# A change to a kernel

A Trainium2 kernel in raw Bass. Each change is traced through the code before it is run; then its result is given, and at the end why.

## The inputs

The reference program's inputs, by name, type and shape:

~~~text
x: float32 [32, 256, 256]
ctx_1024: float32 [32, 256, 256]
itok_Bx1xSx1_0_63: int32 [32, 1, 256, 1]
L0_attn_Wq: float32 [256, 1024]
L0_attn_Wk: float32 [256, 256]
L0_attn_Wv: float32 [256, 256]
L0_attn_Wo: float32 [1024, 256]
L0_xattn_ln_q_w: float32 [256]
L0_xattn_ln_q_b: float32 [256]
L0_xattn_w_q: float32 [256, 256]
L0_xattn_b_q: float32 [256]
L0_xattn_ln_k_w: float32 [256]
L0_xattn_ln_k_b: float32 [256]
L0_xattn_w_k: float32 [256, 256]
L0_xattn_b_k: float32 [256]
L0_xattn_ln_v_w: float32 [256]
L0_xattn_ln_v_b: float32 [256]
L0_xattn_w_v: float32 [256, 256]
L0_xattn_b_v: float32 [256]
L0_xattn_ln_o_w: float32 [256]
L0_xattn_ln_o_b: float32 [256]
L0_xattn_w_o: float32 [256, 256]
L0_xattn_b_o: float32 [256]
L0_ffn_w_gate: float32 [1024, 256]
L0_ffn_w_up: float32 [1024, 256]
L0_ffn_w_down: float32 [256, 1024]
~~~

## The kernel

This version passes the check below. Parts that the changes do not touch are left out, as marked.

~~~python
from contextlib import ExitStack
import numpy as np
import concourse.bass as bass
from concourse import mybir
ALU = mybir.AluOpType
ACT = mybir.ActivationFunctionType
F32 = mybir.dt.float32
BF16 = mybir.dt.bfloat16
F32R = mybir.dt.float32r
I32 = mybir.dt.int32
AX_X = mybir.AxisListType.X
P = 128
B, L, D = 32, 256, 256
TT = L // P
KT = D // P
H, KV, HD = 16, 4, 64
PAIRS = H // 2
XH, XD = 16, 16
WIN = 64
XT = 4
INNER = 1024
IC = INNER // P
MAGIC = 12582912.0
# ... lines 24 to 29 left out
COUNT = dict(
# ... lines 31 to 39 left out
    quant_x=4, xs_ready=1, xs_tanh=1, xq_shift=1, xq_ready=1, XQ_mm=1, xqT_ready=1, G_mm=4, tanh_ready=4, gate_ready=4, U_mm=4, h_ready=4,
    quant_h=8, hs_ready=2, hq_shift=2, hq_ready=2, HT_mm=2, hqT_ready=2, D_mm=2, y3_ready=2,
    z_st=2, z_mv=2, z_eps=1, z_neg=1, z_rstd=1, z_bias=1, out_ready=1, w_mean=1,
)
BANKS = dict(K=3, V=3, Q=3, kT=4, qT=4, O=4, W=4, T=2, TX=3, G=5, U=6, NX=7, QX=7, QXT=7, KV=7, KXT=7, OX=7, BX=7,
# ... lines 45 to 50 stand in the diff
        (2, 'load_cell'), (3, 'load_vs'), (2, 'load_ctxT'), (3, 'fill_kx'), (2, 'load_xtok'), (2, 'load_ctx'),
        (0, 'load_xT'), (4, 'store'),
# ... lines 53 to 221 left out
TAIL = {
# ... lines 223 to 227 left out
    "pe": [
# ... lines 229 to 233 left out
        (29, 'U', 1), (31, 'T', 6), (30, 'KXT'), (29, 'G', 2), (31, 'T', 7), (31, 'S', 5), (29, 'U', 2), (31, 'O', 1),
        (31, 'T', 8), (29, 'G', 3), (29, 'U', 3), (30, 'QXT'), (31, 'T', 9), (31, 'S', 6), (30, 'SX', 0), (31, 'W', 0),
# ... lines 236 to 249 stand in the diff
        (28, 'D', 1), (28, 'ZS'), (31, 'qT', 1), (31, 'R', 0), (31, 'R', 1), (31, 'S', 1), (31, 'R', 2), (29, 'BX', 0),
        (31, 'Q', 0, 2), (29, 'BX', 1), (29, 'OS'), (30, 'O', 3), (29, 'NO'), (31, 'S', 2), (31, 'Q', 1, 2), (29, 'PO'),
        (29, 'FS'), (30, 'W', 1), (31, 'R', 3), (31, 'R', 4), (31, 'R', 5), (30, 'KV', 0), (29, 'QN'), (31, 'qT', 2),
# ... lines 253 to 285 stand in the diff
        (31, 'R', 1), (31, 'R', 2), (28, 'ZS'), (30, 'CS'), (31, 'Q', 0, 2), (29, 'OS'), (31, 'Q', 1, 2), (29, 'FS'),
# ... lines 287 to 294 stand in the diff
EMPTIED = {
    ("K",): ("rot_prod", 1), ("V",): ("v_ready", 0),
# ... lines 297 to 299 left out
    ("PO",): ("y2_ready", 0), ("XQ",): ("xqT_ready", 0),
}
# ... lines 302 to 307 stand in the diff
EMPTIED.update({("OX", g): ("ox_ready", g) for g in range(2)})
EMPTIED.update({("BX", q): ("o_ready", q) for q in range(TT)})
EMPTIED.update({("G", n): ("gate_ready", n) for n in range(4)})
EMPTIED.update({("U", n): ("h_ready", n) for n in range(4)})
# ... lines 312 to 325 stand in the diff
def build(nc, a, out):
    with ExitStack() as ctx:
        def sb(name, shape, dt=F32):
            return ctx.enter_context(nc.sbuf_tensor(name, shape, dt))
        sem = {name: ctx.enter_context(nc.semaphore(name)) for name in COUNT}
        sem["begun"] = ctx.enter_context(nc.semaphore("begun"))
        first_loaded = [ctx.enter_context(nc.semaphore(f"first{i}_loaded")) for i in range(3)]
        tables_loaded = [ctx.enter_context(nc.semaphore(f"{n}_loaded")) for n in ("rope", "alibi")]
        gb_loaded = ctx.enter_context(nc.semaphore("gb_loaded"))
        w_split = ctx.enter_context(nc.semaphore("w_split"))
        w_rounded = ctx.enter_context(nc.semaphore("w_rounded"))
        crossed_rounded = ctx.enter_context(nc.semaphore("crossed_rounded"))
        w_sums = ctx.enter_context(nc.semaphore("w_sums"))
        later_loaded = [ctx.enter_context(nc.semaphore(f"{n}_loaded")) for n in ("crossed", "wo", "ternary")]
        pool_consts = ctx.enter_context(nc.semaphore("pool_consts"))
        pre_dve = ctx.enter_context(nc.semaphore("pre_dve"))
        waits_passed = ctx.enter_context(nc.semaphore("waits_passed"))
# ... lines 343 to 345 left out
        psum = [ctx.enter_context(nc.psum_tensor(f"bank{i}", [P, 512], F32)) for i in range(8)]
        def at(name, batch, k=0):
            count = batch * COUNT[name] + k + 1
            return (sem[name], count) if count > 0 else (sem["begun"], 1)
# ... lines 350 to 359 left out
        wqx_hi = sb("wqx_hi", [P, KT, D], F32R)
        wqx_lo = sb("wqx_lo", [P, KT, D], F32R)
        wkvx_hi = sb("wkvx_hi", [P, KT, 2 * D], F32R)
        wkvx_lo = sb("wkvx_lo", [P, KT, 2 * D], F32R)
        wox_hi = sb("wox_hi", [P, KT, D], F32R)
        wox_lo = sb("wox_lo", [P, KT, D], F32R)
# ... lines 366 to 409 left out
        yT_hi = sb("yT_hi", [P, KT, L], F32R)
        yT_lo = sb("yT_lo", [P, KT, L], F32R)
        y_bn, c_bn, o_bn, f_bn, z_bn = [sb(f"{n}_bn", [P, TT, 6]) for n in "ycofz"]
        y_mv, c_mv, o_mv, f_mv, z_mv = [sb(f"{n}_mv", [P, TT, 2]) for n in "ycofz"]
        y_var, c_var, o_var, f_var, z_var = [sb(f"{n}_var", [P, 2 * TT]) for n in "ycofz"]
        y_rstd, c_rstd, o_rstd, f_rstd, z_rstd = [sb(f"{n}_rstd", [P, 2 * TT]) for n in "ycofz"]
        y_negm = sb("y_negm", [P, TT])
        qx_tok = sb("qx_tok", [P, TT, D])
        kx_tok = sb("kx_tok", [P, TT, D])
        ctxt = kx_tok
        q_sin = sb("q_sin", [P, TT, D])
        k_sin = sb("k_sin", [P, TT, D])
        qx = sb("qx", [P, KT, L])
        kxT = k_sin
        kx = sb("kx", [P, KT, 4, L])
        vx = sb("vx", [P, TT, XH, 32])
        vs = sb("vs", [P, XH, 32])
        mask = sb("mask", [P, TT, P])
        px = sb("px", [P, 2, 8, P])
        nmx = sb("nmx", [P, 32])
        pTx = sb("pTx", [P, 8, TT, P])
# ... lines 431 to 433 left out
        noT_hi, noT_lo = yT_hi, yT_lo
        y2 = x1
        x2 = sb("x2", [P, TT, D])
        amx = sb("amx", [P, TT])
        ax = sb("ax", [P, 6, TT])
        xshift = q_sin
        xq = sb("xq", [P, TT, D], BF16)
        xqT = sb("xqT", [P, KT, L], BF16)
        hh = sb("hh", [P, TT, INNER])
        hs = sb("hs", [P, 5, TT])
        hq = sb("hq", [P, INNER], BF16)
        hqT = sb("hqT", [P, IC, P], BF16)
        f_bias = sb("f_bias", [P, TT])
# ... lines 447 to 452 stand in the diff
        raw_w = [hh[:].rearrange("p t n -> p (t n)")[:, 0:QKV], px[:].rearrange("p s h n -> p (s h n)")[:, 0:QKV]]
        spare = [t[:].rearrange(p) for t, p in ((hh, "p t n -> p (t n)"), (px, "p s h n -> p (s h n)"))]
# ... lines 455 to 484 left out
        out_dram = out.rearrange("(b t p) d -> b p t d", t=TT, p=P)
# ... lines 486 to 488 left out
        def _(sp):
            def one(ap, b):
                return ap[bass.ds(b, 1)]
            def run(steps):
                for place, (b, *step) in enumerate(steps):
# ... lines 494 to 543 left out
                    elif kind == "load_vs":
                        sp.wait_ge(*at("vx_ready", b, 1))
                        sp.wait_ge(*at("OX_mm", b - 1, 1))
                        sp.dma_start(vs[0:WIN, :, :], vx[WIN:P, 0, :, :]).then_inc(sem["vs_loaded"], 16)
# ... lines 548 to 554 stand in the diff
        def _(pe):
            mm = nc.tensor.matmul
            def transposes(bank, blocks):
                for n, src in enumerate(blocks):
                    last = nc.tensor.transpose(bank[:, n * P:(n + 1) * P], src, ident[:])
                return last
            def transposes16(bank, blocks):
                for n, src in enumerate(blocks):
                    last = nc.tensor.transpose(bank[:].bitcast(BF16)[:, n * P:(n + 1) * P], src, ident16[:])
                return last
            def project(n, t, to, cols):
                parts = ((x_hi, w_hi), (x_lo, w_hi), (x_hi, w_lo))
                for i in range(KT * 3):
# ... lines 568 to 579 stand in the diff
                if n == 1:
                    pe.wait_ge(later_loaded[0], 16 * len(later_loads[0]))
                    pe.wait_ge(pre_dve, P_WIDE)
                    for m, w in enumerate(crossed):
                        for k in range(KT):
                            last = mm(psum[5 + m // 2][:, (m % 2) * D:(m % 2 + 1) * D], bwide[:, m, k, :], w[:, k, :],
# ... lines 586 to 593 left out
                elif n == 3:
                    pe.wait_ge(pre_dve, P_CENTRED)
                    for m in range(2):
                        last = transposes(psum[5 + m], [tok_bias[m][:, t, k * P:(k + 1) * P] for k in range(KT) for t in range(TT)])
                    last.then_inc(pre_pe, 1)
                elif n == 5:
                    pe.wait_ge(w_sums, 3)
                    pe.wait_ge(*freed(sem, 7, order("pe"), place))
                    mm(psum[7][:, 0:3], ones[:], wsum[:], start=True, stop=True).then_inc(pre_pe, 1)
                elif n == 8:
                    pe.wait_ge(pre_dve, PRE_DVE)
# ... lines 605 to 611 stand in the diff
                        pe.wait_ge(wo_split, 2)
                    elif kind == "prep":
# ... lines 614 to 621 stand in the diff
                        pe.wait_ge(*at("x_lo", b))
                        pe.wait_ge(*freed(sem, bank, steps, place))
                        for t in range(TT):
                            last = project(0, t, psum[bank][:, t * 256:(t + 1) * 256], slice(0, 256))
                        last.then_inc(sem["proj_mm"], 1)
                    elif kind == "V":
                        pe.wait_ge(*freed(sem, bank, steps, place))
                        pe.wait_ge(*at("x_lo", b))
                        for t in range(TT):
                            last = project(1, t, psum[bank][:, t * 256:(t + 1) * 256], slice(256, 512))
# ... lines 632 to 683 left out
                    elif kind == "W":
# ... lines 685 to 688 left out
                        for t in range(TT):
                            for i in range(PAIRS // 2 * 3):
                                k, (xs, ws) = i // 3, parts[i % 3]
                                last = mm(psum[bank][:, t * D:(t + 1) * D], xs[:, k, t * P:(t + 1) * P], ws[:, PAIRS // 2 * h + k, :],
                                          start=i == 0, stop=i == PAIRS // 2 * 3 - 1)
                        last.then_inc(sem["W_mm"], 1)
                    elif kind == "NX":
                        pe.wait_ge(*at("y_ready", b))
                        pe.wait_ge(*freed(sem, bank, steps, place))
                        transposes(psum[bank], [y[:, t, k * P:(k + 1) * P] for k in range(KT) for t in range(TT)])\
                            .then_inc(sem["NX_mm"], 1)
# ... lines 700 to 706 stand in the diff
                        transposes(psum[bank], [qx_tok[:, t, k * P:(k + 1) * P] for k in range(KT) for t in range(TT)])\
                            .then_inc(sem["QXT_mm"], 1)
                    elif kind == "KV":
                        t, = args
                        pe.wait_ge(*at("c_lo", b))
                        pe.wait_ge(*freed(sem, bank, steps, place))
                        parts = ((c_hi, wkvx_hi), (c_lo, wkvx_hi), (c_hi, wkvx_lo))
                        for i in range(KT * 3):
                            k, (xs, ws) = i // 3, parts[i % 3]
                            last = mm(psum[bank][:], xs[:, k, t * P:(t + 1) * P], ws[:, k, :], start=i == 0, stop=i == KT * 3 - 1)
# ... lines 717 to 722 left out
                    elif kind == "SX":
                        s, = args
                        g, second = s // 2, s % 2
# ... lines 726 to 744 stand in the diff
                    elif kind == "TX":
                        s, e = args
                        pe.wait_ge(*at("px_exp", b, 2 * s + e))
                        pe.wait_ge(*freed(sem, bank, steps, place))
                        transposes(psum[bank], [px[:, s % 2, 4 * e + h, :] for h in range(4)]).then_inc(sem["TX_mm"], 1)
                    elif kind == "OX":
                        g, = args
                        if g == 0:
                            pe.wait_ge(*at("vx_ready", b, 1))
                            pe.wait_ge(*landed("vs_loaded", b))
                        pe.wait_ge(*at("pTx_ready", b, 4 * g + 3))
                        pe.wait_ge(*freed(sem, bank, steps, place))
                        for e in range(2):
                            for values, tile, lo, hi in ((vx[:, 0, :, :], 0, 0, P), (vs[:], 1, P, P + WIN), (vx[:, 1, :, :], 1, P + WIN, L)):
                                for h in range(4):
                                    last = mm(psum[bank][32 * h:32 * h + 32, e * L + lo:e * L + hi], values[:, 8 * g + 4 * e + h, :],
                                              pTx[:, 4 * e + h, tile, lo - tile * P:hi - tile * P], start=True, stop=True)
                        last.then_inc(sem["OX_mm"], 1)
# ... lines 763 to 767 left out
                    elif kind == "NO":
                        pe.wait_ge(*at("o_ready", b, 1))
                        pe.wait_ge(*freed(sem, bank, steps, place))
                        transposes(psum[bank], [o_tok[:, t, k * P:(k + 1) * P] for k in range(KT) for t in range(TT)])\
                            .then_inc(sem["NO_mm"], 1)
# ... lines 773 to 779 stand in the diff
                        transposes16(psum[bank], [xq[:, t, k * P:(k + 1) * P] for k in range(KT) for t in range(TT)])\
                            .then_inc(sem["XQ_mm"], 1)
                    elif kind == "G":
# ... lines 783 to 787 left out
                        for k in range(KT):
                            last = mm(psum[bank][:], xqT[:, k, t * P:(t + 1) * P], wg16[:, k, c * 512:(c + 1) * 512],
# ... lines 790 to 816 left out
        def _(dve):
# ... lines 818 to 876 left out
            def ternary(m):
# ... lines 878 to 880 left out
                v.tensor_scalar(stage[m], stage[m], MAGIC, 1.0, ALU.subtract, ALU.min).then_inc(pre_dve, 1)
                dve.wait_ge(pre_dve, done + 2)
                v.tensor_scalar((wg16, wu16, wd16)[m][:].rearrange("p k n -> p (k n)"), stage[m], -1.0, None, ALU.max).then_inc(pre_dve, 1)
                dve.wait_ge(pre_dve, done + 3)
# ... lines 885 to 891 stand in the diff
                        for k in range(KT):
                            dve.wait_ge(w_rounded, KT * i + k + 1)
                            v.tensor_tensor(w_lo[:, k, cols], raw_w[k][:, cols], w_hi[:, k, cols].bitcast(F32), ALU.subtract).then_inc(w_split, 1)
# ... lines 895 to 941 left out
                                    .then_inc(sem["s_neg"], 1)
# ... lines 943 to 978 left out
                    elif kind == "QX":
# ... lines 980 to 983 left out
                        for t in range(TT):
# ... lines 985 to 989 left out
                            for i in range(2):
                                ins = v.scalar_tensor_tensor(
# ... lines 992 to 997 stand in the diff
                            .then_inc(sem["qxT_ready"], 1)
                    elif kind == "CS":
                        dve.wait_ge(*landed("ctx_loaded", b))
                        for t in range(TT):
                            v.bn_stats(c_bn[:, t, :], ctxt[:, t, :]).then_inc(sem["c_st"], 1)
# ... lines 1003 to 1038 left out
                    elif kind == "SX":
# ... lines 1040 to 1042 left out
                        dve.wait_ge(*at("SX_mm", b, s))
                        dve.sem_inc(waits_passed, 1)
# ... lines 1045 to 1053 stand in the diff
                        dve.wait_ge(*at("BX_mm", b, q))
                        v.reciprocal(recx[:, q, :], heads[:, :, XD]).then_inc(sem["sx_recip"], 1)
# ... lines 1056 to 1074 left out
                    elif kind == "FS":
                        dve.wait_ge(*at("y2_ready", b))
                        for t in range(TT):
                            v.bn_stats(f_bn[:, t, :], y2[:, t, :]).then_inc(sem["f_st"], 1)
                        dve.wait_ge(*at("f_st", b, 1))
                        dve.sem_inc(waits_passed, 1)
                        for t in range(TT):
# ... lines 1082 to 1088 stand in the diff
                        ins.then_inc(sem["quant_x"], 1)
                        dve.wait_ge(*at("quant_x", b, 1))
                        v.reciprocal(ax[:, 1, :], ax[:, 0, :]).then_inc(sem["quant_x"], 1)
                        for t in range(TT):
                            ins = v.tensor_scalar(ax[:, 3, t:t + 1], ax[:, 0, t:t + 1], 1.0 / 127.0, None, ALU.mult)
                        ins.then_inc(sem["quant_x"], 1)
                        dve.wait_ge(*at("quant_x", b, 2))
                        for t in range(TT):
                            ins = v.tensor_scalar(ax[:, 2, t:t + 1], ax[:, 1, t:t + 1], 127.0, None, ALU.mult)
                        ins.then_inc(sem["xs_ready"], 1)
                        dve.wait_ge(*at("tanh_ready", b - 1, 3))
                        dve.wait_ge(*at("quant_x", b, 3))
                        for t in range(TT):
                            v.tensor_scalar(ax[:, 5, t:t + 1], ax[:, 3, t:t + 1], ax[:, 3, t:t + 1], wk1[:, 1:2], ALU.mult, ALU.mult)
# ... lines 1103 to 1108 stand in the diff
                        v.tensor_scalar(xq[:], xshift[:], MAGIC, 127.0, ALU.subtract, ALU.min).then_inc(sem["xq_ready"], 1)
                    elif kind == "XQ":
# ... lines 1111 to 1113 left out
                    elif kind == "U":
                        n, = args
# ... lines 1116 to 1122 stand in the diff
                        v.tensor_tensor(part, part, bank[:], ALU.mult).then_inc(sem["h_ready"], 1)
                    elif kind == "HS":
                        t, = args
                        dve.wait_ge(*at("h_ready", b, 2 * t + 1))
                        v.tensor_reduce(hs[:, 0, t:t + 1], hh[:, t, :], AX_X, ALU.max, apply_absolute_value=True).then_inc(sem["quant_h"], 1)
                        dve.wait_ge(*at("quant_h", b, 4 * t))
                        v.tensor_scalar(hs[:, 1, t:t + 1], hs[:, 0, t:t + 1], ax[:, 5, t:t + 1], EPS, ALU.mult, ALU.max).then_inc(sem["quant_h"], 1)
                        dve.wait_ge(*at("quant_h", b, 4 * t + 1))
                        v.reciprocal(hs[:, 2, t:t + 1], hs[:, 1, t:t + 1]).then_inc(sem["quant_h"], 1)
# ... lines 1132 to 1137 stand in the diff
                        dve.wait_ge(*at("HT_mm", b, t - 1))
                        v.tensor_scalar(hq[:], hh[:, t, :], MAGIC, 127.0, ALU.subtract, ALU.min).then_inc(sem["hq_ready"], 1)
# ... lines 1140 to 1142 left out
                        v.tensor_scalar(hqT[:], bank[:].bitcast(BF16).rearrange("p (k n) -> p k n", k=IC),
                                        -128.0, None, ALU.max).then_inc(sem["hqT_ready"], 1)
# ... lines 1145 to 1156 stand in the diff
                            v.bn_aggr(z_mv[:, t, :], z_bn[:, t, :]).then_inc(sem["z_mv"], 1)
            dve.wait_ge(pool_consts, POOL_CONSTS)
            run(order("dve"))
        @block.scalar
        def _(act):
# ... lines 1162 to 1168 stand in the diff
                        act.wait_ge(first_loaded[i], 16 * KT)
                        for k in range(KT):
# ... lines 1171 to 1206 left out
                        ins.then_inc(sem["x2_ready"], 1)
# ... lines 1208 to 1211 left out
                        ins.then_inc(sem["out_ready"], 1)
# ... lines 1213 to 1251 left out
                        nc.scalar.copy(yT_hi[:], bank[:].rearrange("p (k n) -> p k n", k=KT)).then_inc(sem["yT_hi"], 1)
                    elif kind == "NO":
                        act.wait_ge(*at("NO_mm", b))
                        nc.scalar.copy(noT_hi[:], bank[:].rearrange("p (k n) -> p k n", k=KT)).then_inc(sem["noT_hi"], 1)
# ... lines 1256 to 1267 left out
                            .then_inc(sem["pTx_ready"], 1)
# ... lines 1269 to 1286 left out
        def _(pool):
            g = nc.gpsimd
            def run(steps):
                for place, (b, *step) in enumerate(steps):
# ... lines 1291 to 1344 left out
                        g.tensor_tensor(qx_tok[:], qx_tok[:], q_sin[:], ALU.add).then_inc(sem["qx_rot"], 1)
# ... lines 1346 to 1354 left out
                    elif kind == "OS":
                        pool.wait_ge(*at("o_mv", b, 1))
                        pool.sem_inc(waits_passed, 1)
                        g.tensor_scalar(o_var[:, 0:TT], o_mv[:, :, 1], EPS, None, ALU.add).then_inc(sem["o_eps"], 1)
                        pool.wait_ge(*at("o_eps", b))
                        g.tensor_tensor(o_rstd[:, 0:TT], o_var[:, 0:TT], minus_half[:, 0:TT], ALU.pow).then_inc(sem["o_rstd"], 1)
                    elif kind == "FS":
# ... lines 1362 to 1373 stand in the diff
                        pool.sem_inc(waits_passed, 1)
                        for t in range(TT):
                            ins = g.tensor_scalar(xshift[:, t, :], x2[:, t, :], ax[:, 2, t:t + 1], MAGIC, ALU.mult, ALU.add)
                        ins.then_inc(sem["xq_shift"], 1)
                    elif kind == "HS":
                        t, = args
                        pool.wait_ge(*at("hs_ready", b, t))
                        pool.sem_inc(waits_passed, 1)
                        g.tensor_scalar(hh[:, t, :], hh[:, t, :], hs[:, 3, t:t + 1], MAGIC, ALU.mult, ALU.add).then_inc(sem["hq_shift"], 1)
                    elif kind == "ZS":
# ... lines 1384 to 1395 stand in the diff
            g.memset(vx[:], 0.0).then_inc(pool_consts, 1)
# ... lines 1397 to 1451 left out
~~~

## The check

Each version is built for the chip and then run in the instruction-level simulator with its race detector on. The run must end, and the outputs must be finite and agree with the reference within bounds. A version can fail by a data race, a semaphore race, a deadlock, NaN or inf, wrong values, a read of memory that it has not written, or a refusal by the build. The simulator fills memory that was never written with NaN and refuses most reads of bytes that still belong to an earlier tile. The race detector takes semaphore waits and drains, with what follows from them, as order. Queue order serves between TensorE's matmuls and transposes, except in the row-tile case below; on another engine it does not order a compute instruction's write after an earlier compute instruction's read, whatever the distance. It also counts as data races, when nothing orders them, two engines on one PSUM bank and 32-partition quadrant, reads included; two matmuls from different row tiles of one tiling mode into one bank and quadrant; and two Pool instructions in which different Q7 cores both read or both write the same 16 partitions, the cores being counted from each operand's start partition. A wait on an engine's compute instruction covers its earlier compute instructions. Most reads of SBUF or PSUM bytes last written under another tensor's name are refused, padding included.

## Change 1, to the kernel above

~~~diff
--- before.py
+++ after.py
@@ -45,6 +45,11 @@
              NO=7, PO=7, XQ=7, HT=7, D=7)
 SCORES = (0, 1)
 XSCORES = (5, 6)
+LAST_BANKS = {("KV", 0): 0, ("KV", 1): 1, ("KXT",): 0, ("NX",): 4, ("QX",): 2, ("QXT",): 4, ("OX", 0): 2, ("OX", 1): 2, ("BX", 0): 0, ("BX", 1): 1,
+              ("NO",): 2, ("PO",): 4, ("HT", 0): 7, ("HT", 1): 4, ("D", 0): 2, ("D", 1): 3}
+LAST_BANKS.update({("TX", s, e): 3 + e for s in range(4) for e in range(2)})
+LAST_BANKS.update({(kind, n): (5, 6, 0, 1)[2 * (n % 2) + (kind == "U")] for kind in "GU" for n in range(4)})
+LAST_XSCORES = (0, 1)
 RAW = 8
 BODY = {
     "sp": [
@@ -236,14 +241,17 @@
         (31, 'T', 10), (30, 'TX', 0, 0), (30, 'SX', 1), (30, 'TX', 0, 1), (31, 'T', 11), (31, 'S', 7), (30, 'TX', 1, 0),
         (30, 'SX', 2), (31, 'O', 2), (30, 'TX', 1, 1), (29, 'HT', 0), (30, 'SX', 3), (30, 'OX', 0), (30, 'TX', 2, 0),
         (31, 'T', 12), (29, 'D', 0), (30, 'TX', 2, 1), (29, 'HT', 1), (30, 'TX', 3, 0), (29, 'D', 1), (30, 'TX', 3, 1),
-        (30, 'OX', 1), (31, 'T', 13), (30, 'BX', 0), (31, 'T', 14), (30, 'BX', 1), (31, 'T', 15), (30, 'NO'),
-        (31, 'O', 3), (30, 'PO'), (31, 'fill', 0, 6), (31, 'KV', 0), (31, 'fill', 0, 10), (31, 'KV', 1), (31, 'W', 1), (30, 'XQ'), (31, 'fill', 0, 4), (31, 'NX'), (30, 'G', 0),
-        (30, 'U', 0), (31, 'QX'), (30, 'G', 1), (30, 'U', 1), (31, 'fill', 0, 8), (31, 'KXT'), (31, 'fill', 0, 8), (31, 'QXT'), (30, 'fill', 0, 4), (30, 'G', 2), (30, 'U', 2),
-        (30, 'G', 3), (30, 'U', 3), (31, 'fill', 0, 11), (31, 'SX', 0), (31, 'fill', 0, 14), (31, 'SX', 1), (31, 'fill', 0, 4), (31, 'TX', 0, 0), (31, 'TX', 0, 1), (30, 'HT', 0),
-        (31, 'SX', 2), (31, 'fill', 0, 4), (31, 'TX', 1, 0), (31, 'TX', 1, 1), (31, 'SX', 3), (31, 'OX', 0), (31, 'TX', 2, 0), (30, 'D', 0),
-        (31, 'TX', 2, 1), (30, 'HT', 1), (31, 'TX', 3, 0), (30, 'D', 1), (31, 'fill', 0, 6), (31, 'TX', 3, 1), (31, 'fill', 0, 3), (31, 'OX', 1), (31, 'fill', 0, 4), (31, 'BX', 0),
-        (31, 'fill', 0, 4), (31, 'BX', 1), (31, 'fill', 0, 5), (31, 'NO'), (31, 'fill', 0, 9), (31, 'PO'), (31, 'fill', 0, 64), (31, 'XQ'), (31, 'fill', 0, 2), (31, 'G', 0), (31, 'U', 0), (31, 'fill', 0, 8), (31, 'G', 1), (31, 'U', 1),
-        (31, 'fill', 0, 8), (31, 'G', 2), (31, 'U', 2), (31, 'fill', 0, 12), (31, 'G', 3), (31, 'U', 3), (31, 'fill', 0, 16), (31, 'HT', 0), (31, 'fill', 0, 9), (31, 'D', 0), (31, 'fill', 0, 8), (31, 'HT', 1), (31, 'fill', 0, 8), (31, 'D', 1),
+        (30, 'OX', 1), (31, 'KV', 0), (31, 'T', 13), (30, 'BX', 0), (31, 'T', 14), (31, 'KV', 1), (30, 'BX', 1),
+        (31, 'T', 15), (30, 'NO'), (31, 'O', 3), (30, 'PO'), (31, 'KXT'), (31, 'W', 1), (31, 'fill', 3, 5), (30, 'XQ'),
+        (31, 'NX'), (31, 'fill', 3, 6), (30, 'G', 0), (30, 'U', 0), (31, 'QX'), (30, 'G', 1), (31, 'fill', 3, 12),
+        (31, 'QXT'), (30, 'U', 1), (31, 'fill', 3, 3), (31, 'SX', 0), (31, 'fill', 2, 12), (31, 'SX', 1), (31, 'TX', 0, 0),
+        (31, 'TX', 0, 1), (30, 'G', 2), (30, 'U', 2), (31, 'SX', 2), (31, 'TX', 1, 0), (31, 'TX', 1, 1), (30, 'G', 3),
+        (30, 'U', 3), (31, 'SX', 3), (31, 'OX', 0), (31, 'TX', 2, 0), (31, 'TX', 2, 1), (31, 'fill', 7, 4), (31, 'TX', 3, 0),
+        (31, 'TX', 3, 1), (31, 'OX', 1), (30, 'HT', 0), (31, 'BX', 0), (31, 'BX', 1), (31, 'fill', 5, 4), (31, 'NO'),
+        (30, 'D', 0), (30, 'HT', 1), (31, 'PO'), (30, 'D', 1), (31, 'fill', 5, 42), (31, 'XQ'), (31, 'fill', 3, 2),
+        (31, 'G', 0), (31, 'U', 0), (31, 'G', 1), (31, 'U', 1), (31, 'fill', 3, 8), (31, 'G', 2), (31, 'U', 2),
+        (31, 'fill', 3, 8), (31, 'G', 3), (31, 'U', 3), (31, 'fill', 3, 16), (31, 'HT', 0), (31, 'fill', 3, 8), (31, 'D', 0),
+        (31, 'fill', 3, 8), (31, 'HT', 1), (31, 'fill', 5, 4), (31, 'D', 1),
     ],
     "dve": [
         (29, 'SX', 3), (30, 'CS'), (28, 'D', 0), (30, 'R', 15), (31, 'kT'), (28, 'HT', 1), (31, 'S', 0), (30, 'mask'),
@@ -253,33 +261,32 @@
         (29, 'QC'), (30, 'KV', 1), (31, 'S', 3), (31, 'R', 6), (29, 'XQ'), (30, 'YS'), (31, 'O', 0), (30, 'NX'),
         (31, 'R', 7), (31, 'S', 4), (29, 'U', 0), (30, 'QX'), (29, 'U', 1), (31, 'qT', 3), (30, 'KXT'), (31, 'R', 8),
         (31, 'R', 9), (29, 'HS', 0), (29, 'U', 2), (31, 'S', 5), (30, 'QXT'), (29, 'U', 3), (31, 'O', 1), (31, 'S', 6),
-        (31, 'R', 10), (31, 'R', 11), (31, 'R', 12), (30, 'SX', 0), (31, 'W', 0), (29, 'HS', 1), (30, 'SX', 1),
-        (31, 'S', 7), (29, 'HC', 0), (30, 'SX', 2), (29, 'HT', 0), (29, 'HC', 1), (31, 'R', 13), (31, 'R', 14),
-        (31, 'R', 15), (30, 'SX', 3), (31, 'CS'), (29, 'D', 0), (29, 'HT', 1), (29, 'D', 1), (29, 'ZS'), (31, 'mask'),
-        (31, 'O', 2), (30, 'BX', 0), (30, 'BX', 1), (30, 'OS'), (30, 'NO'), (31, 'O', 3), (30, 'PO'), (30, 'FS'),
-        (31, 'KV', 0), (30, 'QN'), (31, 'KV', 1), (30, 'QC'), (31, 'W', 1), (30, 'XQ'), (31, 'YS'), (31, 'NX'),
-        (30, 'U', 0), (31, 'QX'), (30, 'U', 1), (31, 'KXT'), (30, 'HS', 0), (30, 'U', 2), (31, 'QXT'), (30, 'U', 3),
-        (30, 'HS', 1), (31, 'SX', 0), (30, 'HC', 0), (31, 'SX', 1), (30, 'HT', 0), (30, 'HC', 1), (31, 'SX', 2),
-        (31, 'SX', 3), (30, 'D', 0), (30, 'HT', 1), (30, 'D', 1), (30, 'ZS'), (31, 'BX', 0), (31, 'BX', 1), (31, 'OS'),
-        (31, 'NO'), (31, 'PO'), (31, 'FS'), (31, 'QN'), (31, 'QC'), (31, 'XQ'), (31, 'U', 0), (31, 'U', 1), (31, 'HS', 0),
-        (31, 'U', 2), (31, 'U', 3), (31, 'HC', 0), (31, 'HS', 1), (31, 'HT', 0), (31, 'HC', 1), (31, 'D', 0),
-        (31, 'HT', 1), (31, 'D', 1), (31, 'ZS'),
+        (31, 'R', 10), (31, 'R', 11), (31, 'R', 12), (30, 'SX', 0), (31, 'W', 0), (29, 'HS', 1), (30, 'SX', 1), (31, 'S', 7),
+        (29, 'HC', 0), (30, 'SX', 2), (29, 'HT', 0), (29, 'HC', 1), (31, 'R', 13), (31, 'R', 14), (31, 'R', 15),
+        (30, 'SX', 3), (31, 'CS'), (29, 'D', 0), (29, 'HT', 1), (29, 'D', 1), (29, 'ZS'), (31, 'mask'), (31, 'O', 2),
+        (31, 'KV', 0), (30, 'BX', 0), (30, 'BX', 1), (31, 'KV', 1), (30, 'OS'), (30, 'NO'), (31, 'O', 3), (30, 'PO'),
+        (30, 'FS'), (31, 'KXT'), (30, 'QN'), (30, 'QC'), (31, 'W', 1), (31, 'YS'), (30, 'XQ'), (31, 'NX'), (30, 'U', 0),
+        (31, 'QX'), (31, 'QXT'), (30, 'U', 1), (31, 'SX', 0), (30, 'HS', 0), (31, 'SX', 1), (31, 'TX', 0, 1), (30, 'U', 2),
+        (31, 'SX', 2), (31, 'TX', 1, 1), (30, 'U', 3), (31, 'SX', 3), (31, 'TX', 2, 1), (30, 'HC', 0), (30, 'HS', 1),
+        (31, 'TX', 3, 1), (30, 'HT', 0), (31, 'BX', 0), (31, 'BX', 1), (31, 'OS'), (30, 'HC', 1), (31, 'NO'), (30, 'D', 0),
+        (30, 'HT', 1), (31, 'PO'), (31, 'FS'), (30, 'D', 1), (30, 'ZS'), (31, 'X2'), (31, 'QN'), (31, 'QC'), (31, 'XQ'),
+        (31, 'U', 0), (31, 'U', 1), (31, 'HS', 0), (31, 'U', 2), (31, 'U', 3), (31, 'HC', 0), (31, 'HS', 1), (31, 'HT', 0),
+        (31, 'HC', 1), (31, 'D', 0), (31, 'HT', 1), (31, 'D', 1), (31, 'ZS'), (31, 'out'),
     ],
     "act": [
         (29, 'TX', 1, 1), (29, 'SX', 2), (29, 'OX', 0), (29, 'TX', 2, 0), (30, 'T', 13), (31, 'kT'), (29, 'TX', 2, 1),
         (29, 'SX', 3), (29, 'TX', 3, 0), (30, 'T', 14), (31, 'qT', 1), (29, 'TX', 3, 1), (31, 'S', 0), (29, 'OX', 1),
-        (30, 'T', 15), (31, 'S', 1), (31, 'Q', 0, 2), (30, 'O', 3), (31, 'T', 0), (28, 'out'), (29, 'NO'),
-        (31, 'Q', 1, 2), (31, 'T', 1), (31, 'S', 2), (29, 'X2'), (31, 'qT', 2), (31, 'V'), (31, 'T', 2), (31, 'T', 3),
-        (31, 'S', 3), (31, 'O', 0), (31, 'T', 4), (30, 'NX'), (29, 'G', 0), (31, 'T', 5), (31, 'S', 4), (29, 'G', 1),
-        (31, 'qT', 3), (31, 'T', 6), (31, 'C'), (29, 'G', 2), (31, 'T', 7), (31, 'O', 1), (31, 'T', 8), (29, 'G', 3),
-        (31, 'S', 5), (31, 'T', 9), (31, 'S', 6), (30, 'SX', 0), (30, 'TX', 0, 0), (31, 'T', 10), (30, 'TX', 0, 1),
-        (30, 'SX', 1), (31, 'T', 11), (30, 'TX', 1, 0), (31, 'S', 7), (30, 'TX', 1, 1), (30, 'SX', 2), (30, 'OX', 0),
-        (30, 'TX', 2, 0), (30, 'SX', 3), (30, 'TX', 2, 1), (30, 'TX', 3, 0), (30, 'TX', 3, 1), (31, 'O', 2),
-        (31, 'T', 12), (30, 'OX', 1), (31, 'T', 13), (31, 'T', 14), (31, 'T', 15), (30, 'NO'), (31, 'O', 3), (29, 'out'),
-        (30, 'X2'), (31, 'NX'), (30, 'G', 0), (30, 'G', 1), (30, 'G', 2), (30, 'G', 3), (31, 'SX', 0), (31, 'TX', 0, 0),
-        (31, 'TX', 0, 1), (31, 'SX', 1), (31, 'TX', 1, 0), (31, 'TX', 1, 1), (31, 'SX', 2), (31, 'OX', 0),
-        (31, 'TX', 2, 0), (31, 'SX', 3), (31, 'TX', 2, 1), (31, 'TX', 3, 0), (31, 'TX', 3, 1), (31, 'OX', 1), (31, 'NO'),
-        (30, 'out'), (31, 'X2'), (31, 'G', 0), (31, 'G', 1), (31, 'G', 2), (31, 'G', 3), (31, 'out'),
+        (30, 'T', 15), (31, 'S', 1), (31, 'Q', 0, 2), (30, 'O', 3), (31, 'T', 0), (28, 'out'), (29, 'NO'), (31, 'Q', 1, 2),
+        (31, 'T', 1), (31, 'S', 2), (29, 'X2'), (31, 'qT', 2), (31, 'V'), (31, 'T', 2), (31, 'T', 3), (31, 'S', 3),
+        (31, 'O', 0), (31, 'T', 4), (30, 'NX'), (29, 'G', 0), (31, 'T', 5), (31, 'S', 4), (29, 'G', 1), (31, 'qT', 3),
+        (31, 'T', 6), (31, 'C'), (29, 'G', 2), (31, 'T', 7), (31, 'O', 1), (31, 'T', 8), (29, 'G', 3), (31, 'S', 5),
+        (31, 'T', 9), (31, 'S', 6), (30, 'SX', 0), (30, 'TX', 0, 0), (31, 'T', 10), (30, 'TX', 0, 1), (30, 'SX', 1),
+        (31, 'T', 11), (30, 'TX', 1, 0), (31, 'S', 7), (30, 'TX', 1, 1), (30, 'SX', 2), (30, 'OX', 0), (30, 'TX', 2, 0),
+        (30, 'SX', 3), (30, 'TX', 2, 1), (30, 'TX', 3, 0), (30, 'TX', 3, 1), (31, 'O', 2), (31, 'T', 12), (30, 'OX', 1),
+        (31, 'T', 13), (31, 'T', 14), (31, 'T', 15), (30, 'NO'), (31, 'O', 3), (29, 'out'), (30, 'X2'), (31, 'NX'),
+        (30, 'G', 0), (30, 'G', 1), (31, 'SX', 0), (31, 'TX', 0, 0), (31, 'SX', 1), (30, 'G', 2), (31, 'TX', 1, 0),
+        (31, 'SX', 2), (30, 'G', 3), (31, 'OX', 0), (31, 'TX', 2, 0), (31, 'SX', 3), (31, 'TX', 3, 0), (31, 'OX', 1),
+        (31, 'NO'), (30, 'out'), (31, 'G', 0), (31, 'G', 1), (31, 'G', 2), (31, 'G', 3),
     ],
     "pool": [
         (30, 'R', 11), (30, 'R', 12), (28, 'HS', 1), (30, 'R', 13), (30, 'R', 14), (30, 'C'), (30, 'R', 15), (31, 'R', 0),
@@ -287,8 +294,8 @@
         (31, 'R', 3), (31, 'R', 4), (31, 'R', 5), (29, 'QN'), (31, 'R', 6), (30, 'YS'), (30, 'KV', 1), (30, 'X1'),
         (31, 'R', 7), (31, 'R', 8), (31, 'R', 9), (30, 'QX'), (31, 'R', 10), (31, 'R', 11), (31, 'C'), (29, 'HS', 0),
         (29, 'HS', 1), (31, 'R', 12), (31, 'R', 13), (31, 'R', 14), (31, 'R', 15), (31, 'CS'), (29, 'ZS'), (30, 'OS'),
-        (30, 'FS'), (30, 'QN'), (31, 'YS'), (31, 'KV', 1), (31, 'X1'), (31, 'QX'), (30, 'HS', 0), (30, 'HS', 1),
-        (30, 'ZS'), (31, 'OS'), (31, 'FS'), (31, 'QN'), (31, 'HS', 0), (31, 'HS', 1), (31, 'ZS'),
+        (31, 'KV', 1), (30, 'FS'), (30, 'QN'), (31, 'YS'), (31, 'X1'), (30, 'HS', 0), (30, 'HS', 1), (31, 'OS'), (31, 'FS'),
+        (30, 'ZS'), (31, 'HS', 0), (31, 'ZS'),
     ],
 }
 P_WIDE, P_BIAS, P_CENTRED, P_CROSSED, PRE_DVE = 4, 14, 38, 43, 56
@@ -302,6 +309,7 @@
 EMPTIED["prep", 5] = ("w_mean", 0)
 EMPTIED.update({("qT", u): ("q_ready", u) for u in range(4)})
 EMPTIED.update({("O", u): ("oT_ready", u) for u in range(4)})
+EMPTIED.update({("S", p): ("s_neg", 4 * p + 3) for p in range(PAIRS)})
 EMPTIED.update({("T", n): ("pT_ready", n) for n in range(H)})
 EMPTIED.update({("SX", s): ("sx_neg", 8 * s + 7) for s in range(4)})
 EMPTIED.update({("TX", s, e): ("pTx_ready", 2 * s + e) for s in range(4) for e in range(2)})
@@ -312,14 +320,20 @@
 EMPTIED.update({("HT", t): ("hqT_ready", t) for t in range(TT)})
 EMPTIED.update({("D", t): ("y3_ready", t) for t in range(TT)})
 EMPTIED.update({("KV", t): ("vx_ready", t) for t in range(TT)})
-def holds(kind, bank):
-    return bank in (XSCORES if kind == "SX" else SCORES if kind == "S" else (RAW,) if kind in ("load_xT", "load_ctxT") else (BANKS.get(kind),))
+def home(batch, kind, *args):
+    return LAST_BANKS.get((kind, *args), BANKS.get(kind)) if batch == B - 1 else BANKS.get(kind)
+def xscores(batch):
+    return LAST_XSCORES if batch == B - 1 else XSCORES
+def holds(batch, kind, args, bank):
+    if kind in ("SX", "S"):
+        return bank in (xscores(batch) if kind == "SX" else SCORES)
+    return bank == (RAW if kind in ("load_xT", "load_ctxT") else home(batch, kind, *args))
 FILL = max(x[0] for steps in BODY.values() for x in steps) + 1
 def order(engine):
     return HEAD[engine] + [(it - lag, *step) for it in range(FILL, B) for lag, *step in BODY[engine]] + TAIL[engine]
 def freed(sem, bank, steps, n):
     for batch, *step in reversed(steps[:n]):
-        if holds(step[0], bank) or (step == ["prep", 5] and bank == 7):
+        if holds(batch, step[0], step[1:], bank) or (step == ["prep", 5] and bank == 7):
             name, k = EMPTIED[tuple(step)]
             return sem[name], batch * COUNT[name] + k + 1
     return sem["begun"], 1
@@ -447,6 +461,7 @@
         z_bias = sb("z_bias", [P, TT])
         f_neg = sb("f_neg", [P, TT])
         z_neg = sb("z_neg", [P, TT])
+        x2_last = px[:].rearrange("p s h n -> p (s h n)")[:, 0:TT * D].rearrange("p (t n) -> p t n", t=TT)
         y3 = x2
         stage = [pTx[:].rearrange("p h t n -> p (h t n)"), hh[:].rearrange("p t n -> p (t n)"),
                  px[:].rearrange("p s h n -> p (s h n)")]
@@ -548,7 +563,7 @@
                         sp.dma_start(vs[WIN:P, :, :], vx[0:WIN, 1, :, :]).then_inc(sem["vs_loaded"], 16)
                     elif kind == "store":
                         sp.wait_ge(*at("out_ready", b))
-                        sp.dma_start(one(out_dram, b).rearrange("a p t d -> (a p) t d"), y3[:]).then_inc(sem["stored"], 16)
+                        sp.dma_start(one(out_dram, b).rearrange("a p t d -> (a p) t d"), (x2_last if b == B - 1 else y3[:])).then_inc(sem["stored"], 16)
             run(order("sp"))
             sp.wait_ge(*landed("stored", B - 1))
         @block.tensor
@@ -568,12 +583,12 @@
                     k, (xs, ws) = i // 3, parts[i % 3]
                     last = mm(to, xs[:, k, t * P:(t + 1) * P], ws[:, k, cols], start=i == 0, stop=i == KT * 3 - 1)
                 return last
-            def by_token(xs, ws):
+            def by_token(bank, xs, ws):
                 parts = ((xs[0], ws[0]), (xs[1], ws[0]), (xs[0], ws[1]))
                 for t in range(TT):
                     for i in range(KT * 3):
                         k, (x, w) = i // 3, parts[i % 3]
-                        last = mm(psum[7][:, t * D:(t + 1) * D], x[:, k, t * P:(t + 1) * P], w[:, k, :], start=i == 0, stop=i == KT * 3 - 1)
+                        last = mm(bank[:, t * D:(t + 1) * D], x[:, k, t * P:(t + 1) * P], w[:, k, :], start=i == 0, stop=i == KT * 3 - 1)
                 return last
             def prepare(n, place):
                 crossed = (raw_kvx[:, :, 0:D], raw_qx, raw_kvx[:, :, D:2 * D], raw_ox)
@@ -605,7 +620,7 @@
             def run(steps):
                 for place, (b, *step) in enumerate(steps):
                     kind, args = step[0], step[1:]
-                    bank = BANKS.get(kind)
+                    bank = home(b, kind, *args)
                     if kind == "first":
                         pe.wait_ge(w_split, KT * args[0] + KT)
                     elif kind == "wo_ready":
@@ -614,8 +629,9 @@
                         prepare(*args, place)
                     elif kind == "fill":
                         bank, count = args
-                        if bank:
+                        if bank == 6 and b < B - 1:
                             pe.wait_ge(pre_dve, P_CENTRED + 2)
+                        pe.wait_ge(*freed(sem, bank, steps, place))
                         for i in range(count):
                             mm(psum[bank][:, 0:2 * P], ident16[:], ones[:].bitcast(BF16), start=True, stop=True)
                     elif kind == "K":
@@ -700,7 +716,7 @@
                     elif kind == "QX":
                         pe.wait_ge(*at("yT_ready", b))
                         pe.wait_ge(*freed(sem, bank, steps, place))
-                        by_token((yT_hi, yT_lo), (wqx_hi, wqx_lo)).then_inc(sem["QX_mm"], 1)
+                        by_token(psum[bank], (yT_hi, yT_lo), (wqx_hi, wqx_lo)).then_inc(sem["QX_mm"], 1)
                     elif kind == "QXT":
                         pe.wait_ge(*at("qx_rot", b))
                         pe.wait_ge(*freed(sem, bank, steps, place))
@@ -726,19 +742,19 @@
                         if s == 0:
                             pe.wait_ge(*at("qxT_ready", b))
                             pe.wait_ge(*landed("kx_filled", b))
-                        pe.wait_ge(*freed(sem, XSCORES[0], steps, place))
-                        pe.wait_ge(*freed(sem, XSCORES[1], steps, place))
+                        pe.wait_ge(*freed(sem, xscores(b)[0], steps, place))
+                        pe.wait_ge(*freed(sem, xscores(b)[1], steps, place))
                         if not second:
                             for r in range(2):
                                 rows = slice(r * 64, (r + 1) * 64)
-                                last = mm(psum[XSCORES[r]][:].rearrange("p (h n) -> p h n", h=4), qx[rows, g, 0:P], kx[rows, g, :, 0:P],
+                                last = mm(psum[xscores(b)[r]][:].rearrange("p (h n) -> p h n", h=4), qx[rows, g, 0:P], kx[rows, g, :, 0:P],
                                           start=True, stop=True)
                         else:
                             pe.sem_inc(waits_passed, 1)
                             for i in range(2):
                                 for r in range(2):
                                     rows = slice(r * 64, (r + 1) * 64)
-                                    last = mm(psum[XSCORES[r]][i * WIN:(i + 1) * WIN, :].rearrange("p (h n) -> p h n", h=4),
+                                    last = mm(psum[xscores(b)[r]][i * WIN:(i + 1) * WIN, :].rearrange("p (h n) -> p h n", h=4),
                                               qx[rows, g, P + i * WIN:P + (i + 1) * WIN],
                                               kx[rows, g, :, (i + 1) * WIN:(i + 1) * WIN + P], start=True, stop=True)
                         last.then_inc(sem["SX_mm"], 1)
@@ -773,7 +789,7 @@
                     elif kind == "PO":
                         pe.wait_ge(*at("noT_ready", b))
                         pe.wait_ge(*freed(sem, bank, steps, place))
-                        by_token((noT_hi, noT_lo), (wox_hi, wox_lo)).then_inc(sem["PO_mm"], 1)
+                        by_token(psum[bank], (noT_hi, noT_lo), (wox_hi, wox_lo)).then_inc(sem["PO_mm"], 1)
                     elif kind == "XQ":
                         pe.wait_ge(*at("xq_ready", b))
                         pe.wait_ge(*freed(sem, bank, steps, place))
@@ -885,7 +901,7 @@
             def run(steps):
                 for place, (b, *step) in enumerate(steps):
                     kind, args = step[0], step[1:]
-                    bank = psum[BANKS.get(kind, 0)]
+                    bank = psum[home(b, kind, *args) or 0]
                     if kind == "first":
                         i, = args
                         cols = slice(512 * i, 512 * i + 512)
@@ -992,6 +1008,9 @@
                                     out=sines[:, :, i * 8:(i + 1) * 8], in0=heads[:, :, (1 - i) * 8:(2 - i) * 8], scalar=scale,
                                     in1=ropex[:, 1, 1, t:t + 1, i * 8:(i + 1) * 8].to_broadcast([P, XH, 8]), op0=ALU.mult, op1=ALU.mult)
                         ins.then_inc(sem["qx_prod"], 1)
+                        if b == B - 1:
+                            dve.wait_ge(*at("qx_prod", b))
+                            v.tensor_tensor(qx_tok[:], qx_tok[:], q_sin[:], ALU.add).then_inc(sem["qx_rot"], 1)
                     elif kind == "QXT":
                         dve.wait_ge(*at("QXT_mm", b))
                         v.tensor_tensor(qx[:], bank[:].rearrange("p (k n) -> p k n", k=KT), turned_bias[:, 1, :, :], ALU.add)\
@@ -1045,9 +1064,26 @@
                         for r in range(2):
                             for h in range(4):
                                 i = 4 * r + h
-                                v.tensor_tensor_reduce(out=px[:, s % 2, i, :], in0=psum[XSCORES[r]][:, h * P:(h + 1) * P],
+                                v.tensor_tensor_reduce(out=px[:, s % 2, i, :], in0=psum[xscores(b)[r]][:, h * P:(h + 1) * P],
                                                        in1=mask[:, s % 2, :], scale=-1.0, scalar=3.0e38, op0=ALU.add, op1=ALU.min,
                                                        accum_out=nmx[:, 8 * s + i:8 * s + i + 1]).then_inc(sem["sx_neg"], 1)
+                    elif kind == "TX":
+                        s, e = args
+                        dve.wait_ge(*at("TX_mm", b, 2 * s + e))
+                        v.tensor_copy(pTx[:, 4 * e:4 * e + 4, s % 2, :], bank[:].rearrange("p (h n) -> p h n", h=4))\
+                            .then_inc(sem["pTx_ready"], 1)
+                    elif kind == "X2":
+                        dve.wait_ge(*at("f_rstd", b))
+                        dve.sem_inc(waits_passed, 1)
+                        for t in range(TT):
+                            ins = v.tensor_scalar(x2_last[:, t, :], y2[:, t, :], f_mv[:, t, 0:1], f_rstd[:, t:t + 1], ALU.subtract, ALU.mult)
+                        ins.then_inc(sem["x2_ready"], 1)
+                    elif kind == "out":
+                        dve.wait_ge(*at("z_rstd", b))
+                        dve.sem_inc(waits_passed, 1)
+                        for t in range(TT):
+                            ins = v.tensor_scalar(x2_last[:, t, :], x2_last[:, t, :], z_mv[:, t, 0:1], z_rstd[:, t:t + 1], ALU.subtract, ALU.mult)
+                        ins.then_inc(sem["out_ready"], 1)
                     elif kind == "BX":
                         q, = args
                         heads = bank[:].rearrange("p (h n) -> p h n", h=XH)
@@ -1082,7 +1118,7 @@
                             v.bn_aggr(f_mv[:, t, :], f_bn[:, t, :]).then_inc(sem["f_mv"], 1)
                     elif kind == "QN":
                         dve.wait_ge(*at("x2_ready", b))
-                        v.tensor_reduce(amx[:], x2[:], AX_X, ALU.max, apply_absolute_value=True).then_inc(sem["quant_x"], 1)
+                        v.tensor_reduce(amx[:], x2_last if b == B - 1 else x2[:], AX_X, ALU.max, apply_absolute_value=True).then_inc(sem["quant_x"], 1)
                         dve.wait_ge(*at("quant_x", b, 0))
                         for t in range(TT):
                             ins = v.tensor_scalar(ax[:, 0, t:t + 1], amx[:, t:t + 1], EPS, None, ALU.max)
@@ -1103,6 +1139,12 @@
                         for t in range(TT):
                             ins = v.tensor_scalar(ax[:, 4, t:t + 1], ax[:, 3, t:t + 1], wk1[:, 0:1], None, ALU.mult)
                         ins.then_inc(sem["xs_tanh"], 1)
+                        if b == B - 1:
+                            dve.wait_ge(*at("xs_ready", b))
+                            dve.sem_inc(waits_passed, 1)
+                            for t in range(TT):
+                                ins = v.tensor_scalar(xshift[:, t, :], x2_last[:, t, :], ax[:, 2, t:t + 1], MAGIC, ALU.mult, ALU.add)
+                            ins.then_inc(sem["xq_shift"], 1)
                     elif kind == "QC":
                         dve.wait_ge(*at("xq_shift", b))
                         dve.wait_ge(*at("XQ_mm", b - 1))
@@ -1116,7 +1158,7 @@
                         t, c = n // 2, n % 2
                         part = hh[:, t, c * 512:(c + 1) * 512]
                         dve.wait_ge(*at("tanh_ready", b, n))
-                        v.scalar_tensor_tensor(out=part, in0=part, scalar=1.0, in1=psum[BANKS["G"]][:], op0=ALU.add, op1=ALU.mult)\
+                        v.scalar_tensor_tensor(out=part, in0=part, scalar=1.0, in1=psum[home(b, "G", n)][:], op0=ALU.add, op1=ALU.mult)\
                             .then_inc(sem["gate_ready"], 1)
                         dve.wait_ge(*at("gate_ready", b, n))
                         dve.wait_ge(*at("U_mm", b, n))
@@ -1132,6 +1174,9 @@
                         v.tensor_scalar(hs[:, 4, t:t + 1], hs[:, 1, t:t + 1], 1.0 / 127.0, wk1[:, 2:3], ALU.mult, ALU.mult).then_inc(sem["quant_h"], 1)
                         dve.wait_ge(*at("quant_h", b, 4 * t + 2))
                         v.tensor_scalar(hs[:, 3, t:t + 1], hs[:, 2, t:t + 1], 127.0, ax[:, 5, t:t + 1], ALU.mult, ALU.mult).then_inc(sem["hs_ready"], 1)
+                        if b == B - 1 and t == 1:
+                            dve.wait_ge(*at("hs_ready", b, t))
+                            v.tensor_scalar(hh[:, t, :], hh[:, t, :], hs[:, 3, t:t + 1], MAGIC, ALU.mult, ALU.add).then_inc(sem["hq_shift"], 1)
                     elif kind == "HC":
                         t, = args
                         dve.wait_ge(*at("hq_shift", b, t))
@@ -1145,12 +1190,13 @@
                     elif kind == "D":
                         t, = args
                         dve.wait_ge(*at("D_mm", b, t))
-                        v.scalar_tensor_tensor(out=y3[:, t, :], in0=bank[:, 0:D], scalar=hs[:, 4, t:t + 1], in1=x2[:, t, :],
+                        rows = (x2_last if b == B - 1 else x2)[:, t, :]
+                        v.scalar_tensor_tensor(out=rows, in0=bank[:, 0:D], scalar=hs[:, 4, t:t + 1], in1=rows,
                                                op0=ALU.mult, op1=ALU.add).then_inc(sem["y3_ready"], 1)
                     elif kind == "ZS":
                         dve.wait_ge(*at("y3_ready", b, 1))
                         for t in range(TT):
-                            v.bn_stats(z_bn[:, t, :], y3[:, t, :]).then_inc(sem["z_st"], 1)
+                            v.bn_stats(z_bn[:, t, :], (x2_last if b == B - 1 else y3)[:, t, :]).then_inc(sem["z_st"], 1)
                         dve.wait_ge(*at("z_st", b, 1))
                         dve.sem_inc(waits_passed, 1)
                         for t in range(TT):
@@ -1162,7 +1208,7 @@
             def run(steps):
                 for place, (b, *step) in enumerate(steps):
                     kind, args = step[0], step[1:]
-                    bank = psum[BANKS.get(kind, 0)]
+                    bank = psum[home(b, kind, *args) or 0]
                     if kind == "first":
                         i, = args
                         cols = slice(512 * i, 512 * i + 512)
@@ -1362,12 +1408,14 @@
                         pool.wait_ge(*at("f_mv", b, 1))
                         pool.sem_inc(waits_passed, 1)
                         g.tensor_scalar(f_var[:, 0:TT], f_mv[:, :, 1], EPS, None, ALU.add).then_inc(sem["f_eps"], 1)
-                        g.tensor_scalar(f_neg[:], f_mv[:, :, 0], -1.0, None, ALU.mult).then_inc(sem["f_neg"], 1)
+                        if b < B - 1:
+                            g.tensor_scalar(f_neg[:], f_mv[:, :, 0], -1.0, None, ALU.mult).then_inc(sem["f_neg"], 1)
                         pool.wait_ge(*at("f_eps", b))
                         g.tensor_tensor(f_rstd[:, 0:TT], f_var[:, 0:TT], minus_half[:, 0:TT], ALU.pow).then_inc(sem["f_rstd"], 1)
-                        pool.wait_ge(*at("f_neg", b))
-                        pool.wait_ge(*at("f_rstd", b))
-                        g.tensor_tensor(f_bias[:], f_neg[:], f_rstd[:, 0:TT], ALU.mult).then_inc(sem["f_bias"], 1)
+                        if b < B - 1:
+                            pool.wait_ge(*at("f_neg", b))
+                            pool.wait_ge(*at("f_rstd", b))
+                            g.tensor_tensor(f_bias[:], f_neg[:], f_rstd[:, 0:TT], ALU.mult).then_inc(sem["f_bias"], 1)
                     elif kind == "QN":
                         pool.wait_ge(*at("xq_ready", b - 1))
                         pool.wait_ge(*at("xs_ready", b))
@@ -1384,12 +1432,14 @@
                         pool.wait_ge(*at("z_mv", b, 1))
                         pool.sem_inc(waits_passed, 1)
                         g.tensor_scalar(z_var[:, 0:TT], z_mv[:, :, 1], EPS, None, ALU.add).then_inc(sem["z_eps"], 1)
-                        g.tensor_scalar(z_neg[:], z_mv[:, :, 0], -1.0, None, ALU.mult).then_inc(sem["z_neg"], 1)
+                        if b < B - 1:
+                            g.tensor_scalar(z_neg[:], z_mv[:, :, 0], -1.0, None, ALU.mult).then_inc(sem["z_neg"], 1)
                         pool.wait_ge(*at("z_eps", b))
                         g.tensor_tensor(z_rstd[:, 0:TT], z_var[:, 0:TT], minus_half[:, 0:TT], ALU.pow).then_inc(sem["z_rstd"], 1)
-                        pool.wait_ge(*at("z_neg", b))
-                        pool.wait_ge(*at("z_rstd", b))
-                        g.tensor_tensor(z_bias[:], z_neg[:], z_rstd[:, 0:TT], ALU.mult).then_inc(sem["z_bias"], 1)
+                        if b < B - 1:
+                            pool.wait_ge(*at("z_neg", b))
+                            pool.wait_ge(*at("z_rstd", b))
+                            g.tensor_tensor(z_bias[:], z_neg[:], z_rstd[:, 0:TT], ALU.mult).then_inc(sem["z_bias"], 1)
             pool.sem_inc(sem["begun"], 1)
             g.memset(ident[:], 0.0).then_inc(pool_consts, 1)
             g.memset(ident16[:], 0.0).then_inc(pool_consts, 1)
~~~

### Trace

1. Hunks in order.
 - Tables: `LAST_BANKS`, `LAST_XSCORES` give batch 31 its own PSUM banks. KV is in 0/1, NX, QXT and PO in 4, QX, OX and NO in 2, TX in `3 + e`, SX in 0/1, G/U in 5, 6, 0, 1.
 - TAIL reorder for pe, dve, act, pool. Batch 31 `TX s,1`, `X2` and `out` move to dve; pool loses `(31,'QX')`, `(31,'QN')`, `(31,'HS',1)`.
 - `EMPTIED["S", p]`, `home`, `xscores`, `holds`, `freed` take the batch into account.
 - `x2_last`: a view of the first 512 floats of `px`, used by store, D, QN, ZS, X2 and out.
 - PE: `by_token` takes a bank; fill waits on `freed`; SX uses `xscores(b)`.
 - DVE: batch 31 rotary add (`qx_rot`), new `TX` branch (`pTx_ready`), `X2` (`x2_ready`), `out` (`out_ready`), shifts in QN (`xq_shift`) and HS 1 (`hq_shift`).
 - Pool: `f_neg`, `f_bias`, `z_neg`, `z_bias` skipped at b = 31.

2. `x2_last` is `px[:, 0, 0:4, :]`, 2 × 256 of px's 2048 floats per partition. Does a late reader of px still use those bytes when DVE `X2` writes them? The last PE reader is `TX 2,0`. `X2` waits `f_rstd` of 31, which follows FS, PO, NO, BX and OX 1; OX 1 waits on `pTx_ready` 8 of the batch, and OX 1, BX, NO and PO come later than TX on PE. It is still the tensor `px`, so no foreign name is read. The first reader, QN, waits `x2_ready`. Closed.

3. G and U of batch 31: `(5, 6, 0, 1)[2 * (n % 2) + (kind == "U")]` gives n=0: 5/6, n=1: 0/1, n=2: 5/6, n=3: 0/1. DVE's U reads `psum[home(b, "G", n)]` and `bank`, which is `home(b, 'U', n)`. Both agree with PE. For G 1 of 31 in bank 0, `freed` walks back past the fills (no home) to the last holder, SX 3 of 31 with `sx_neg` 32. Closed.

4. Semaphores whose incrementing engine changes at batch 31.
 - `x2_ready`: act for 30, DVE for 31. DVE's `(30,'QN')` waits act's increment before. Ordered.
 - `xq_shift`: pool for 30, DVE for 31; `(30,'QC')` waits the pool increment first. Ordered.
 - `hq_shift`: at 31, t=0 is pool and t=1 is DVE. DVE's list has `(31,'HC',0)` before `(31,'HS',1)`, and HC 0 waits `hq_shift` of t=0. Ordered.
 - `out_ready`: act does `(30,'out')` before `(31,'G',0)`, and DVE's `(31,'U',0)` waits `tanh_ready`, a later act instruction. Ordered.
 - `qx_rot`: DVE's `(30,'QXT')` waits PE's QXT, which waited on pool's `qx_rot` of 30. Ordered.

5. `pTx_ready` is the remaining one, and here the two engines share it inside one batch. Act's list has `(31,'TX',0,0)`, `(31,'TX',1,0)`, `(31,'TX',2,0)`, `(31,'TX',3,0)`; DVE's has `TX 0,1`, `1,1`, `2,1`, `3,1`. With the eight evacuations of a batch named by `("pTx_ready", 2 * s + e)`, batch 31 starts from 248, so the expected values are 249 for (0,0), 250 for (0,1), 251 for (1,0), and so on. Can DVE's increment come before act's?

6. DVE's new branch is
 `dve.wait_ge(*at("TX_mm", b, 2 * s + e))`
 then a `tensor_copy` with `.then_inc(sem["pTx_ready"], 1)`. For (0,1) the only wait is TX_mm at the second transpose group of the batch. PE issues SX 0, SX 1, TX 0,0, TX 0,1. PE's TX 0,1 waits `px_exp` index 1, produced by act's SX 0, and `freed` for bank 4, whose last holder is QXT of 31, emptied by DVE. PE's TX 0,0 uses bank 3. Neither wait needs act to have done its own TX 0,0 copy.

7. Could the DVE steps in front of it supply the order? They are `(30,'U',1)`, `(31,'SX',0)`, `(30,'HS',0)`, `(31,'SX',1)`. U 1 waits `tanh_ready` for G 1 of 30, which act does before SX 0 and so before TX 0,0. SX 1 waits SX_mm, and PE's SX 1 needs banks 0/1 freed by `sx_neg`, a DVE increment. A few lines of DVE SX are left out, but PE issues TX 0,0 only after SX 1, and DVE has nothing further between SX 1 and its TX 0,1. Act's copy needs PE's TX 0,0, so no wait in that prefix that could be met before PE's SX 1 completes orders act's copy. The left-out lines of act's TX could delay act, not DVE. So act's +1 for (0,0) and DVE's +1 for (0,1) are unordered.

8. Who waits on the value between? PE's `(31,'TX',1,0)` calls `freed` for bank 3. Walking back: SX 2 is banks 0/1, `(30,'U',2)` bank 6, `(30,'G',2)` bank 5, TX 0,1 bank 4, then TX 0,0 bank 3. The wait is `pTx_ready >= 249`. It is meant for act's copy out of bank 3, yet DVE's copy out of bank 4 takes 248 to 249 equally well. If DVE finishes first, PE may write bank 3 while act is still reading it. The Trainium skill's PSUM page says the hardware does not arbitrate that and raises a collision error.

9. The next trip is likewise loose. `(31,'TX',1,1)` waits 250 for bank 4; act's increments for (0,0) and (1,0) could make 250 without DVE's (0,1). The OX 0 wait at 252 needs all four of (0,0), (0,1), (1,0), (1,1), since TX 2,0 is issued after OX 0 on PE, so that one is sound. Later pairs (2,0)/(2,1) repeat the pattern for `TX 3,0`: it waits 253, with act's (2,0) and DVE's (2,1) as candidates.

10. Does the DVE copy also overwrite pTx too early? TX 2,1 writes `pTx[:, 4:8, 0, :]`, which OX 0 reads. TX 2,1 follows OX 0 on PE, and the wait on TX_mm covers the earlier PE instructions. That data edge closes.

11. Other new pieces. DVE's rotary add waits `qx_prod` before reading `q_sin`. QN's shift at 31 rewrites `q_sin` long after the add, through PE's QXT and onwards. HS 1 waits `hs_ready` before the in-place shift. The skipped f/z bias increments have no printed batch 31 waiter, because X2 and out of 31 left act. Fill with `freed` falls back to `begun`, which pool increments at the start.

12. Weighing: the `pTx_ready >= 249` wait can be met by either of two unordered increments on every schedule, so the detector should name a semaphore race. A bank 3 data race between act and PE is its consequence and the second candidate. No build refusal or deadlock shows in the printed lines. The forecast is a semaphore race on `pTx_ready` in the last batch.

Verdict before the run: it fails with a semaphore race (chance of passing: 6 in 100).

### Result

The version failed with a semaphore race.

~~~text
SemaphoreRace: Activation (I-40750) increments semaphore 169:pTx_ready from 250 to 251 and is not ordered after PE (I-22429)'s wait for it >= 250, which can be met by DVE (I-32986) (incremented it to 250) and also by this update: on hardware the wait may pass after either.
~~~

## Trying a fix

Step 9 found it: PE's 250 is `(31,'TX',1,1)` waiting for bank 4, DVE's 250 is `TX 0,1`, and Activation's 250-to-251 is `TX 1,0`. A repair must order all eight increments; act's copy lines are left out, so PE's printed `TX` branch gates them.

~~~diff
--- before.py
+++ after.py
@@ -762,4 +762,6 @@
                         s, e = args
                         pe.wait_ge(*at("px_exp", b, 2 * s + e))
+                        if b == B - 1:
+                            pe.wait_ge(*at("pTx_ready", b, 2 * s + e - 1))
                         pe.wait_ge(*freed(sem, bank, steps, place))
                         transposes(psum[bank], [px[:, s % 2, 4 * e + h, :] for h in range(4)]).then_inc(sem["TX_mm"], 1)
~~~

Each batch 31 transpose group now follows the previous copy, and its own copy follows its `TX_mm`, so counts 249 to 256 arrive in one order and every wait is met by the intended increments. The added risk is a deadlock: the printed lists put each awaited copy behind work PE has already issued, so none appears. No semaphore is added. A second fault hidden in the left-out lines remains possible. Chance of passing: 76 in 100.

The patched version passed the check.

The pass confirms that ordering the increments closes the race; the patched version was not run on a chip. The patch cures the fault but adds more order than needed: it gives up, within batch 31, the overlap of a transpose group with the previous group's copy, except at `TX 2,0`, whose previous copy `OX 0` had already awaited. "must order all eight increments" is too strong: by the printed waits, counting the two engines' copies separately would do, with `OX` waiting for both counts. That Activation's copies wait for their `TX_mm` rests on left-out lines.

## Why change 1 failed

The rule: a wait for at least a count is safe from an increment it did not count if that increment is ordered after the wait or after the increments it counted; it can race only if it is ordered after neither, as Activation's 250-to-251 is here. Before the change, Activation alone made every increment of `pTx_ready`, in the order of its list, so a count named one copy.

A chip could be harmed: no printed wait keeps PE's write to bank 4 from DVE's unfinished read of it. The Trainium skill's PSUM page says such a collision raises an error and mostly gives the reader wrong data. Not run.

The trace in hindsight. Right semaphore, but the headline wait was wrong. Step 9 decided it: "`(31,'TX',1,1)` waits 250".
Step 3 false: "last holder, SX 3 of 31": BX 0 holds bank 0 later, so `o_ready`.
Step 8 false: "PE may write bank 3 while act is still reading it". DVE may indeed take 248 to 249, but TX 1,0 first waits `px_exp`, likely from Activation's SX 1, queued after its TX 0,0, so that copy is covered; Activation's SX lines are left out.
Step 9 false: "`TX 3,0`: it waits 253" as the repeat; Activation's SX 3, queued after its TX 2,0, likely covers it in the same way. The repeat is TX 3,1 at 254.
Step 11 false: fill "falls back to `begun`"; the late bank 3 fills find TX 3,0.
Step 12 false: "`pTx_ready >= 249`"; the reported wait is 250.

To carry over. When a change moves some of a step's increments to another engine, recount each wait on that semaphore and ask which other increments could reach its value, after crediting the waits that precede it on the same engine.
